# A change to a kernel

A Trainium2 kernel in raw Bass. Each change is traced through the code before it is run; then its result is given, and at the end why.

## The inputs

From the reference program:

~~~python
kernel_name = 'mk_hybrid_d1_jaxref_r8_8fa225'
~~~

The reference program's inputs, by name, type and shape:

~~~text
L0_attn_a_hidden_states: float32 [4, 512, 128]
L0_attn_a_ln1_g: float32 [128]
L0_attn_a_ln1_b: float32 [128]
L0_attn_a_wq: float32 [128, 128]
L0_attn_a_bq: float32 [128]
L0_attn_a_wk: float32 [128, 128]
L0_attn_a_bk: float32 [128]
L0_attn_a_wv: float32 [128, 128]
L0_attn_a_bv: float32 [128]
L0_attn_a_wproj: float32 [128, 128]
L0_attn_a_bproj: float32 [128]
L0_attn_a_ln2_g: float32 [128]
L0_attn_a_ln2_b: float32 [128]
L0_attn_a_w1: float32 [128, 512]
L0_attn_a_b1: float32 [512]
L0_attn_a_w2: float32 [512, 128]
L0_attn_a_b2: float32 [128]
L0_attn_b_Wq: float32 [128, 128]
L0_attn_b_bq: float32 [128]
L0_attn_b_Wk: float32 [128, 128]
L0_attn_b_bk: float32 [128]
L0_attn_b_Wv: float32 [128, 128]
L0_attn_b_bv: float32 [128]
L0_attn_b_Wo: float32 [128, 128]
L0_attn_b_bo: float32 [128]
L0_ffn_W1: float32 [8, 512, 128]
L0_ffn_W2: float32 [8, 128, 512]
L0_ffn_Wr: float32 [8, 128]
~~~

## The kernel

This version passes the check below. Parts that the changes do not touch are left out, as marked.

~~~python
from contextlib import ExitStack
import numpy as np
import concourse.bass as bass
from concourse import mybir
F32 = mybir.dt.float32
BF16 = mybir.dt.bfloat16
I32 = mybir.dt.int32
ALU = mybir.AluOpType
ACT = mybir.ActivationFunctionType
AXX = mybir.AxisListType.X
P = 128
B, S, D = 4, 512, 128
NT = B * S // P
TB = S // P
# ... lines 15 to 25 left out
NU = len(UNITS)
# ... lines 27 to 30 left out
NE, DFF = 8, 512
KF = DFF // P
DA = 4 * D
FA = DA // P
TOP_K = 2
# ... lines 36 to 42 stand in the diff
XROW = D + 2
# ... lines 44 to 49 left out
NC_ = sum(w for _, w in COLS.values())
# ... lines 51 to 94 left out
    def __init__(self, eng, sem, per, base=0):
        self.eng, self.sem, self.per, self.base, self.n = eng, sem, per, base, 0
    def begin(self, turn):
        self.turn, self.n = turn, 0
    def did(self, ins):
        ins.then_inc(self.sem, 1)
        self.n += 1
# ... lines 102 to 107 left out
        self.eng, self.sem, self.n = eng, sem, 0
    def did(self, ins):
        ins.then_inc(self.sem, 1)
        self.n += 1
    def settle(self):
        self.eng.wait_ge(self.sem, self.n)
def program(nc, a, out):
    ctx = ExitStack()
    with ctx:
        def sb(name, shape, dt=F32):
            return ctx.enter_context(nc.sbuf_tensor(name, shape, dt))
        def sem(name):
            return ctx.enter_context(nc.semaphore(name))
        PS = ctx.enter_context(nc.psum_tensor("PS", [P, 8, 512], F32))
        X = sb("X", [P, NT, D])
        CST = sb("CST", [P, NC_])
        def cst(name):
            o, w = COLS[name]
            return CST[:, o:o + w]
# ... lines 127 to 150 left out
        XN, XZ, HZ = (sb(n, [P, TB, D]) for n in ("XN", "XZ", "HZ"))
# ... lines 152 to 178 left out
        GS, GK = sb("GS", [P, 4, NT]), sb("GK", [P, TOP_K, NT])
# ... lines 180 to 186 stand in the diff
        RW = vb[:, small + 2 * NTILE:small + 4 * NTILE].rearrange("p (i t) -> p i t", i=2)
        EID, ROW = sb("EID", [P, NTILE], I32), sb("ROW", [P, NTILE], I32)
        ID = sb("ID", [P, NTILE], I32)
        XS = [nc.dram_tensor(f"XS{f}", (CAP * NE + P, XROW), F32, kind="Internal").ap() for f in range(2)]
        YY = [nc.dram_tensor(f"YY{f}", (NPAIRS, D), F32, kind="Internal").ap() for f in range(2)]
# ... lines 192 to 194 left out
        XG = [xg[:, 4 * XROW * i:4 * XROW * (i + 1)].rearrange("p (t c) -> p t c", c=XROW) for i in range(3)]
        yl = qkm[:, 6400:6400 + B * TB * TOP_K * D * 2].bitcast(F32)
        YL = [yl[:, TB * TOP_K * D * c:TB * TOP_K * D * (c + 1)].rearrange("p (j k d) -> p j k d", j=TB, k=TOP_K)
# ... lines 198 to 205 stand in the diff
                      (VNW[:], PF[:, 0, :], PF[:, 1, :]))
        BM, BS = sb("BM", [P, 2, NW]), sb("BS", [P, 2, NW])
        s = {n: sem(n) for n in (
# ... lines 209 to 214 left out
            "a_v_ps", "a_vh", "a_s", "a_nm", "a_r", "a_st", "a_pf",
# ... lines 216 to 223 stand in the diff
            "out_done")}
# ... lines 225 to 231 stand in the diff
        block = ctx.enter_context(nc.Block())
        @block.sync
        def _(sp):
            def load(dst, src, name):
                sp.dma_start(dst, src).then_inc(s[name], 16)
# ... lines 237 to 262 left out
            sp.wait_ge(s["ld_const"], 16)
            sp.wait_ge(s["ld_w1"], 16)
# ... lines 265 to 289 stand in the diff
                    sp.dma_start(YL[c].rearrange("p j k d -> p j (k d)"), src).then_inc(s[f"f_yl{c}"], 16)
# ... lines 291 to 293 left out
            for b in range(B):
                sp.wait_ge(s["f_x"], B + b + 1)
                sp.dma_start(ov[:, TB * b:TB * b + TB, :], X[:, TB * b:TB * b + TB, :]).then_inc(s["out_done"], 16)
            sp.wait_ge(s["out_done"], 16 * B)
        LD_QK, LD_ROWS, LD_ATTN = 16 * 6, 16 * 10, 16 * 8
        @block.gpsimd
        def _(pool):
# ... lines 301 to 304 left out
            def rstd(k, name, n, c=TB, o=0):
                pool.wait_ge(s[name + "_var"], n)
                nc.gpsimd.tensor_tensor(SM[:, k, o:o + c], VE[:, o:o + c], NHALF[:, o:o + c], ALU.pow) \
                    .then_inc(s[name + "_rstd"], 1)
# ... lines 309 to 318 left out
            nc.gpsimd.tensor_copy(BEFOREB[:], cst("before")).then_inc(s["pool_consts"], 1)
# ... lines 320 to 334 left out
            def unit_bias(turn, u):
                buf = u % 2
                pool.wait_ge(s["a_nm"], 1 + turn * 2 * NU + 2 * u + 2)
                if u >= 2:
                    pool.wait_ge(s["a_st"], 1 + turn * 2 * NU + 2 * (u - 1))
                else:
                    pool.wait_ge(s["a_st"], 1 + turn * 2 * NU)
# ... lines 342 to 356 stand in the diff
            def biases_a(b):
                pool.wait_ge(s["bias_all"], 1)
# ... lines 359 to 420 stand in the diff
        @block.tensor
        def _(pe):
# ... lines 423 to 443 left out
            def project_qk(b, blocks, banks):
                for n in blocks:
# ... lines 446 to 450 left out
                        pe.wait_ge(s["a_qf"], b * 16 + n - 1)
# ... lines 452 to 466 stand in the diff
                        pe.wait_ge(s["a_nm"], 1 + b * 2 * NU + max(0, 2 * u + k - 1) if u else b * 2 * NU)
# ... lines 468 to 473 left out
                        last.then_inc(s["a_s"], 1)
# ... lines 475 to 482 stand in the diff
                    pe.wait_ge(s["a_r"], 1 + b * NU + u + 1)
# ... lines 484 to 494 left out
                def weighted(u):
                    buf = u % 2
                    pe.wait_ge(s["a_vh"], b * 2 * NU + 2 * u + 2)
# ... lines 498 to 505 left out
                def context_t(u):
                    pe.wait_ge(s["a_c"], 1 + b * 2 * NU + 2 * (u + 1))
# ... lines 508 to 523 stand in the diff
                    if 1 <= t <= NU:
# ... lines 525 to 548 left out
            def hidden_a(b, f):
                if f == 0:
                    pe.wait_ge(s["a_ht"], b + 1)
                mm(PS[:, f, :], W1A[:, f * P:f * P + P], HT[:], start=True, stop=True).then_inc(s["a_h_ps"], 1)
            def output_a(b, tiles):
                pe.wait_ge(s["a_h1"], (b + 1) * FA)
                for j in tiles:
                    o = PS[:, 7, j * D:j * D + D]
                    for k in range(FA):
                        last = mm(o, H1[:, k, j * P:j * P + P], W2A[:, k, :], start=k == 0, stop=k == FA - 1)
                if j == TB - 1:
                    last.then_inc(s["a_y_ps"], 1)
# ... lines 561 to 569 stand in the diff
            def logits(f, c):
                bank, o = LG[f][c]
                pe.wait_ge(s["f_ft"], f * B + c + 1)
                if c:
                    pe.wait_ge(s["f_lg"], f * B + c)
                for j in range(TB):
                    last = mm(PS[:, bank, o + j * NE:o + j * NE + NE], FT[:, c % 2, j * P:j * P + P], WRT[:], start=True,
                              stop=True)
                last.then_inc(s["f_lg_ps"], 1)
            def ranks(f, c):
# ... lines 580 to 589 left out
            def experts(f):
                def turned(g):
                    n = f * NGRP + g
                    pe.wait_ge(s[f"f_xg{n % 3}"], 16 * x_got(f, g))
                    if n >= 2:
                        pe.wait_ge(s["f_fhl"], n - 1)
# ... lines 596 to 602 left out
                    last.then_inc(s["f_gt_ps"], 1)
                which = {}
# ... lines 605 to 611 stand in the diff
                    e = bass.ds(which[t], 1)
                    pe.wait_ge(s["f_fhl"], g + 1)
                    if n >= 3:
                        pe.wait_ge(s["f_hf"], n - 2)
# ... lines 616 to 623 left out
                def outputs(t):
# ... lines 625 to 636 left out
                    last.then_inc(s["f_y"], 1)
                def routed(t):
                    c = B - 1
                    if t == 2:
                        route_x_t(f, c)
                    if t == 3:
                        logits(f, c)
                    if t == 6:
                        ranks(f, c)
                turned(0)
                choose(0)
# ... lines 648 to 659 stand in the diff
            pe.wait_ge(s["ones_ready"], 1)
# ... lines 661 to 680 left out
            for i, row in enumerate((BIASROW[:, 0, :], ROWS[:, 3, :], BIASROW[:, 1, :])):
                last = mm(PS[:, 7, D * i:D * i + D], ONES[:], row, start=True, stop=True)
# ... lines 683 to 689 stand in the diff
                project_qk(b + 1, (7, 8), LATER_BANKS)
                h_t(b)
                for f in range(FA):
# ... lines 693 to 697 left out
                pe.wait_ge(s["a_h1"], b * FA + 2)
# ... lines 699 to 718 left out
            def at(w):
                return w // 4, slice(w % 4 * P, w % 4 * P + P)
            def b_x_t(b):
                pe.wait_ge(s["b_xz"], (b + 1) * TB)
                for j in range(TB):
                    last = tr(PS[:, 6, j * P:j * P + P], XZ[:, j, :])
                last.then_inc(s["b_xt_ps"], 1)
            def b_qk(b):
                pe.wait_ge(s["b_xt"], b + 1)
                mm(PS[:, 7, :], WQB[:], XBT, start=True, stop=True).then_inc(s["b_qk_ps"], 1)
                mm(PS[:, 6, :], WKB[:], XBT, start=True, stop=True).then_inc(s["b_qk_ps"], 1)
            def b_scores(b):
                pe.wait_ge(s["b_qk"], (b + 1) * 2)
                for w in range(NW):
                    c = w * P // 2
                    i, cols = at(w)
                    ins = mm(PS[:, i, cols], QB[:, c:c + P], KB[:, c:c + P], start=True, stop=True)
                    if w in (3, NW - 1):
                        ins.then_inc(s["b_s"], 1)
            def b_values(b):
                for w in range(NW):
                    c = w * P // 2
                    i, cols = at(w)
                    ins = mm(PS[:, 2 + i, cols], XBT[:, c:c + P], WVB[:], start=True, stop=True)
                    if w in (3, NW - 1):
                        ins.then_inc(s["b_v_ps"], 1)
            def b_p_t(b):
                for w in range(NW):
                    i, cols = at(w)
                    if w in (0, 4):
                        pe.wait_ge(s["b_pn"], b * 2 + i + 1)
                    ins = tr(PS[:, i, cols], PN[:, w, :])
                    if w in (3, NW - 1):
                        ins.then_inc(s["b_pt_ps"], 1)
            def b_weighted(b):
                pe.wait_ge(s["b_v"], (b + 1) * 2)
                for w in range(NW):
                    if w in (0, 4):
                        pe.wait_ge(s["b_pt"], b * 2 + w // 4 + 1)
                    c = w // 2 * P
                    last = mm(PS[:, 4 + w % 2, c:c + P], VN[:, w, :], PT[:, w, :], start=True, stop=True)
                last.then_inc(s["b_o"], 1)
            def b_output(b):
                pe.wait_ge(s["b_ot"], b + 1)
                for j in range(TB):
                    o = PS[:, 7, j * D:j * D + D]
                    last = mm(o, OT[:, j * P:j * P + P], WOB[:], start=True, stop=True)
                last.then_inc(s["b_y_ps"], 1)
            experts(0)
            b_x_t(0)
# ... lines 769 to 795 stand in the diff
            fn = nc.scalar.activation
# ... lines 797 to 819 left out
            def units(b, steps, last=False):
                def values_out(u):
                    act.wait_ge(s["a_v_ps"], b * NU + u + 1)
                    for w in range(2):
                        rows = slice(64 * w, 64 * w + 64)
# ... lines 825 to 827 left out
                def exponentials(u):
                    buf = u % 2
                    act.wait_ge(s["a_o"], 1 + b * NU + (u - 1 if u >= 2 else 0))
                    for k in range(2):
                        act.wait_ge(s["a_st"], 1 + b * 2 * NU + 2 * u + k + 1)
                        half = slice(512 * k, 512 * k + 512)
                        fn(PF[:, buf, half], PS[:, 2 + k, :], ACT.Exp).then_inc(s["a_pf"], 1)
                def context_out(u):
                    k, odd = UNITS[u]
                    act.wait_ge(s["a_ct_ps"], 1 + b * NU + u + 1)
                    for w in range(2):
                        c = C0[u] + WIN * w
                        fn((CTO if odd else CTE)[:, :, c:c + WIN],
                           PS[64 * w:64 * w + 64, 7, 0:P].rearrange("c (h q) -> c h q", h=2), ACT.Copy) \
                            .then_inc(s["a_ct"], 1)
# ... lines 843 to 850 stand in the diff
# ... lines 851 to 858 left out
            def h_t(b):
                act.wait_ge(s["a_ht_ps"], b + 1)
# ... lines 861 to 864 left out
            def route_x_t(f, c):
                n = f * B + c
                act.wait_ge(s["f_xt_ps"], n + 1)
                if n >= 2:
                    act.wait_ge(s["f_lg_ps"], n - 1)
                fn(FT[:, n % 2, :], PS[:, XT_BANK[f][c], :], ACT.Copy).then_inc(s["f_ft"], 1)
            x_t(0, FIRST_BANKS)
            act.wait_ge(s["bias_ps"], 1)
            fn(BQK3[:, 0, :], PS[:, 7, 0:NG], ACT.Copy, scale=SCALE_A).then_inc(s["bias_ready"], 1)
            fn(BQK3[:, 1, :], PS[:, 7, NG:2 * NG], ACT.Copy).then_inc(s["bias_ready"], 1)
# ... lines 875 to 880 left out
            fn(WRT[:], PS[:, 7, P:P + NE], ACT.Copy).then_inc(s["wr_ready"], 1)
            act.wait_ge(s["ld_rows"], LD_ROWS)
# ... lines 883 to 889 stand in the diff
                for k in range(FA):
# ... lines 891 to 903 left out
            def experts(f):
                def silu(t):
                    n = f * NTILE + t
                    act.wait_ge(s["f_z"], n + 1)
                    if n >= 3:
                        act.wait_ge(s["f_y"], n - 2)
                    fn(HF[n % 3], PS[:, n % 3, :].rearrange("p (k s) -> p k s", k=KF), ACT.Silu).then_inc(s["f_hf"], 1)
                def y_out(y):
# ... lines 912 to 920 stand in the diff
                    if t == 2:
                        route_x_t(f, B - 1)
                    for y, tiles in enumerate(YGROUPS):
# ... lines 924 to 928 left out
                act.wait_ge(s["f_lg"], (f + 1) * B)
                fn(PRE, PR, ACT.Exp).then_inc(s["f_exp"], 1)
            def b_x_t(b):
                act.wait_ge(s["b_xt_ps"], b + 1)
                fn(XBT, PS[:, 6, :], ACT.Copy).then_inc(s["b_xt"], 1)
            def b_qk(b):
                for m, (dst, bank) in enumerate(((QB, 7), (KB, 6))):
                    act.wait_ge(s["b_qk_ps"], b * 2 + m + 1)
                    fn(dst, PS[:, bank, :], ACT.Identity, bias=COLB[:, m:m + 1]).then_inc(s["b_qk"], 1)
# ... lines 938 to 941 left out
            def b_softmax(b):
                act.wait_ge(s["b_m"], b + 1)
                for w in range(NW):
                    cols = slice(w % 4 * P, w % 4 * P + P)
                    fn(PN[:, w, :], PS[:, w // 4, cols], ACT.Exp, scale=SCALE_B, bias=BM[:, 1, w:w + 1],
                       accum_out=BS[:, 0, w:w + 1]).then_inc(s["b_p"], 1)
            def b_values(b):
                for i, ws in enumerate(halves):
                    act.wait_ge(s["b_v_ps"], b * 2 + i + 1)
                    copy_windows(VN, 2 + i, ws, "b_v")
            def b_p_t(b):
                for i, ws in enumerate(halves):
                    act.wait_ge(s["b_pt_ps"], b * 2 + i + 1)
                    copy_windows(PT, i, ws, "b_pt")
# ... lines 956 to 973 stand in the diff
# ... lines 974 to 980 left out
            def variance(st, tile, var, c=TB, o=0):
                at = slice(o, o + c)
# ... lines 983 to 995 left out
            def normalise(dst, tile, r, name, c=TB, o=0):
                for j in range(c):
                    v.tensor_scalar(dst[:, j, :], tile(j), MV[:, o + j, 0:1], SM[:, r, o + j:o + j + 1],
                                    ALU.subtract, ALU.mult).then_inc(s[name], 1)
# ... lines 1000 to 1011 left out
                v.tensor_scalar(VE[:, 0:TB], SM[:, 2, 0:TB], EPS, None, ALU.add).then_inc(s["a_var"], 1)
# ... lines 1013 to 1027 left out
            def one_head(b, m):
                dve.wait_ge(s["a_qk"], 1 + b * 16 + 8 * (m + 1))
                for i in range(4):
                    rows = slice(32 * i, 32 * i + 32)
                    v.tensor_copy(QKM[rows, m, :, i, :], QK[rows, m, :, :]).then_inc(s["a_mask"], 1)
            def units(b, steps, last=False):
# ... lines 1034 to 1040 left out
                def normalised(u):
# ... lines 1042 to 1047 left out
                    for hh in range(2):
                        rows = slice(64 * hh, 64 * hh + 64)
# ... lines 1050 to 1054 left out
                    for hh in range(2):
                        rows = slice(64 * hh, 64 * hh + 64)
# ... lines 1057 to 1059 left out
                for t in steps:
                    if t == 2:
# ... lines 1062 to 1069 stand in the diff
                        input_variance(b + 1)
# ... lines 1071 to 1077 left out
            def residual(b):
                dve.wait_ge(s["a_proj_ps"], 1 + b + 1)
# ... lines 1080 to 1088 left out
            def output_a(b):
# ... lines 1090 to 1094 left out
                dve.wait_ge(s["a_biased"], b * 2 + 2)
# ... lines 1096 to 1112 stand in the diff
                fs.did(v.tensor_copy(hi, XR[f][c]))
                fs.settle()
                fs.did(v.tensor_tensor(lo, XR[f][c], hi, ALU.subtract))
            def route_choose(f, c):
# ... lines 1117 to 1119 left out
                dve.wait_ge(s["f_lg_ps"], f * B + c + 1)
# ... lines 1121 to 1124 left out
                v.tensor_tensor(PR[:, js], lg, each(GS[:, 0, js]), ALU.subtract).then_inc(s["f_lg"], 1)
# ... lines 1126 to 1146 left out
            def route_place(f, c):
# ... lines 1148 to 1155 left out
                v.tensor_tensor(CNT[:, f, c + 1], CNT[:, f, c], PS[:, bank, o + n:o + n + NE], ALU.add).then_inc(s["f_rk"], 1)
# ... lines 1157 to 1163 left out
            def route_table(f, phase):
                c, t0, t1 = PHASES[phase]
                final, n = phase == len(PHASES) - 1, t1 - t0
                dve.wait_ge(s["f_rk"], f * B + c)
                tiles, experts = (lambda x: x.unsqueeze(2).to_broadcast([P, n, NE]),
# ... lines 1169 to 1183 left out
                fs.did(v.tensor_tensor_scan(end, cst("pad")[:, 0:NE], mine, 0.0, ALU.max, ALU.add))
# ... lines 1185 to 1199 left out
                if f:
                    dve.wait_ge(s["f_z"], f * NTILE)
                v.tensor_scalar(EID[:, ts], oe, 1.0, 1.0, ALU.max, ALU.subtract).then_inc(s["f_table"], 1)
                fs.settle()
                v.tensor_scalar(ROW[:, ts], rw[:, 1], float(CAP * NE), None, ALU.min).then_inc(s["f_table"], 1)
                if not final:
                    fs.did(v.tensor_tensor(TA[:, 5], mine, end, ALU.subtract))
# ... lines 1207 to 1213 stand in the diff
                fs.did(v.tensor_tensor(SEL, TOP, PRE.unsqueeze(1).to_broadcast([P, TOP_K, NT, NE]), ALU.mult))
# ... lines 1215 to 1217 left out
                fs.did(v.tensor_tensor(GS[:, 1, :], GK[:, 0], GK[:, 1], ALU.add))
                fs.settle()
# ... lines 1220 to 1225 stand in the diff
            input_normalised(0)
# ... lines 1227 to 1246 left out
            for i, r in enumerate((2, 4)):
                v.tensor_tensor(BIASROW[:, i, :], PS[0:1, 6, D * i:D * i + D], ROWS[:, r, :], ALU.add) \
# ... lines 1249 to 1260 stand in the diff
                    if n == 7:
                        one_head(b + 1, 0)
                one_head(b + 1, 1)
# ... lines 1264 to 1287 stand in the diff
                def turned(g):
                    n, w = f * NGRP + g, P * len(GROUPS[g])
                    dve.wait_ge(s["f_gt_ps"], n + 1)
                    src = PS[:, 6 + n % 2, :].bitcast(BF16).rearrange("p (h s) -> p h s", h=2)
                    v.tensor_copy(FHL[n % 3][:, :, 0:w], src[:, :, 0:w]).then_inc(s["f_fhl"], 1)
                def identities(g):
                    n, ts = f * NGRP + g, slice(GROUPS[g][0], GROUPS[g][-1] + 1)
# ... lines 1295 to 1301 stand in the diff
                    fs.did(v.tensor_tensor(NEQ[:, ts], XG[n % 3][:, 0:w, D + 1], OE[:, ts], ALU.not_equal))
# ... lines 1303 to 1322 stand in the diff
                route_gates(f)
# ... lines 1324 to 1338 left out
            def b_variance(b):
                bi.begin(b)
                variance(bi, lambda j: X[:, TB * b + j, :], "b_var")
                bi.end()
            def b_normalised(b):
                dve.wait_ge(s["b_rstd"], b + 1)
                normalise(XZ, lambda j: X[:, TB * b + j, :], 0, "b_xz")
            halves = (slice(0, 4), slice(4, NW))
            def b_max(b):
# ... lines 1348 to 1356 left out
            def b_divide(b):
# ... lines 1358 to 1367 left out
            def b_context(b):
                dve.wait_ge(s["b_o"], b + 1)
                bs.did(v.tensor_copy(OT, PS[:, 4, :]))
                bs.settle()
                mid = slice(P // 2, S - P // 2)
                v.tensor_tensor(OT[:, mid], OT[:, mid], PS[:, 5, 0:S - P], ALU.add).then_inc(s["b_ot"], 1)
                bs.end()
            def b_output(b):
                dve.wait_ge(s["b_y_ps"], b + 1)
                dve.wait_ge(s["b_biased"], b + 1)
                xs = X[:, bass.ds(TB * b, TB), :]
                v.tensor_tensor(xs, PS[:, 7, :].rearrange("p (j d) -> p j d", d=D), xs, ALU.add).then_inc(s["b_x"], 1)
# ... lines 1380 to 1386 left out
            b_variance(1)
            combine(0, 2)
# ... lines 1389 to 1426 stand in the diff
PREFIX = {"a": "L0_attn_a_", "b": "L0_attn_b_", "f": "L0_ffn_"}
# ... lines 1428 to 1432 left out
def kernel(**inputs):
# ... lines 1434 to 1437 left out
    for name, given in INPUTS:
        arr = np.ascontiguousarray(inputs[given])
        arrays["in_" + name] = arr
        args[name] = nc.dram_tensor("in_" + name, arr.shape, F32, kind="ExternalInput").ap()
    arrays["in_cst"] = constants()
    args["cst"] = nc.dram_tensor("in_cst", (P, NC_), F32, kind="ExternalInput").ap()
# ... lines 1444 to 1447 left out
~~~

## The check

Each version is built for the chip and then run in the instruction-level simulator with its race detector on. The run must end, and the outputs must be finite and agree with the reference within bounds. A version can fail by a data race, a semaphore race, a deadlock, NaN or inf, wrong values, a read of memory that it has not written, or a refusal by the build. The simulator fills memory that was never written with NaN and refuses most reads of bytes that still belong to an earlier tile.

## Change 1, to the kernel above

~~~diff
--- before.py
+++ after.py
@@ -36,7 +36,10 @@
 NPAIRS = B * S * TOP_K
 CAP = B * S
 NTILE = NPAIRS // P + NE - 1
-PHASES = [(B - 1, 0, 16), (B, 16, NTILE)]
+PHASES = [(2, 0, 8), (3, 8, 16), (B, 16, NTILE)]
+NPH = len(PHASES)
+NY = 4
+PIECE = CAP * NE // P // 16
 GROUPS = [list(range(g, min(g + 4, NTILE))) for g in range(0, NTILE, 4)]
 NGRP = len(GROUPS)
 YGROUPS = [list(range(g, g + 4)) for g in range(0, NTILE - 3, 4)] + [[NTILE - 3, NTILE - 2], [NTILE - 1]]
@@ -180,7 +183,7 @@
         MB = sb("MB", [P, B, TB * NE], BF16)
         CNT, SLOT = sb("CNT", [P, 2, B + 1, NE]), sb("SLOT", [P, TOP_K, NT], I32)
         BEFOREB, ONESB, IDENTB = (sb(n, [P, P], BF16) for n in ("BEFOREB", "ONESB", "IDENTB"))
-        TA, USED = sb("TA", [P, 7, NE]), sb("USED", [P, NE + 1])
+        TA, USED = sb("TA", [P, 8, NE]), sb("USED", [P, NE + 1])
         USED0 = sb("USED0", [P, 1])
         small = 11 * one + 2 * many
         OE, NEQ = (vb[:, small + NTILE * i:small + NTILE * (i + 1)] for i in range(2))
@@ -198,8 +201,8 @@
               for c in range(B)]
         w2r = W2R[:].rearrange("p e f -> p (e f)")
         HF = [w2r[:, 512 * i:512 * i + 512].rearrange("p (k s) -> p k s", k=KF) for i in range(3)]
-        YS = [w2r[:, 3072 + 512 * i:3072 + 512 * i + 512].rearrange("p (t d) -> p t d", d=D) for i in range(2)]
-        XR = [XZ[:], HZ[:], XZ[:], XZ[:]], [x[:, 0:2].rearrange("p j k d -> p (j k) d") for x in YL]
+        YS = [w2r[:, 1536 + 512 * i:1536 + 512 * i + 512].rearrange("p (t d) -> p t d", d=D) for i in range(NY)]
+        XR = [HZ[:], HZ[:], HZ[:], XZ[:]], [x[:, 0:2].rearrange("p j k d -> p (j k) d") for x in YL]
         XBT, QB, KB, OT = (H1[:, i, :] for i in range(4))
         window = "p (w c) -> p w c"
         VN, PN, PT = (x.rearrange(window, c=P)[:, 0:NW, :] for x in
@@ -216,8 +219,8 @@
             "a_o", "a_c", "a_ct_ps", "a_ct", "a_proj_ps", "a_res2", "a_hz", "a_ht_ps",
             "a_ht", "a_h_ps", "a_h1", "a_y_ps", "a_x",
             "f_steps", "f_xz", "f_xt_ps", "f_ft", "f_lg_ps", "f_lg", "f_m", "f_rk_ps", "f_rk", "f_slot", "f_exp", "f_table",
-            "a_var", "a_rstd", "f_var", "f_rstd", "b_var", "b_rstd", "pad_done", "xd_ready", "f_sent0", "f_sent1", "f_xg0", "f_xg1", "f_xg2",
-            "f_gt_ps", "f_fhl", "f_id", "f_z", "f_hf", "f_y", "f_ys", "f_ysent0", "f_ysent1",
+            "a_var", "a_rstd", "f_var", "f_rstd", "b_var", "b_rstd", "pad0", "pad1", "xd_ready", "f_sent0", "f_sent1", "f_sent2", "f_xg0", "f_xg1", "f_xg2",
+            "f_gt_ps", "f_fhl", "f_id", "f_z", "f_hf", "f_y", "f_ys", "f_ysent0", "f_ysent1", "f_ysent2", "f_ysent3",
             "f_yl0", "f_yl1", "f_yl2", "f_yl3", "f_x",
             "b_max_steps", "b_steps", "b_in_steps", "b_xz", "b_xt_ps", "b_xt", "b_qk_ps", "b_qk", "b_s", "b_m", "b_p", "b_pn",
             "b_pt_ps", "b_pt", "b_v_ps", "b_v", "b_o", "b_ot", "b_y_ps", "b_x",
@@ -225,7 +228,11 @@
         ctx.enter_context(nc.allow_non_contiguous_dma(reason="small columns of biases"))
         def y_sent(q, f, upto):
             return sum(len(YGROUPS[y]) for h in range(2) for y in range(len(YGROUPS))
-                       if (h * len(YGROUPS) + y) % 2 == q and h * len(YGROUPS) + y < f * len(YGROUPS) + upto)
+                       if (h * len(YGROUPS) + y) % NY == q and h * len(YGROUPS) + y < f * len(YGROUPS) + upto)
+        def wait_sent(eng, f, upto=NPH):
+            for i, (c, _, _) in enumerate(PHASES[:upto]):
+                n = c - (PHASES[i - 1][0] if i else 0)
+                eng.wait_ge(s[f"f_sent{i}"], 16 * TOP_K * TB * n * (f + 1))
         def x_got(f, g):
             n = f * NGRP + g
             return sum(len(GROUPS[m % NGRP]) for m in range(n % 3, n + 1, 3))
@@ -265,25 +272,28 @@
             sp.wait_ge(s["ld_w2"], 16)
             for f in range(2):
                 rows = XS[f].rearrange("(n p) c -> p n c", p=P)
-                sp.dma_start(rows, cst("pad").unsqueeze(1).to_broadcast([P, CAP * NE // P + 1, XROW])) \
-                    .then_inc(s["pad_done"], 16)
+                for i in range(16):
+                    sp.wait_ge(s["a_st"], 1 + (16 + 3 * i if f else i))
+                    at = slice(PIECE * i, PIECE * i + PIECE + (i == 15))
+                    n = at.stop - at.start
+                    sp.dma_start(rows[:, at, :], cst("pad").unsqueeze(1).to_broadcast([P, n, XROW])) \
+                        .then_inc(s[f"pad{f}"], 16)
             def experts(f):
                 for g, tiles in enumerate(GROUPS):
                     n = f * NGRP + g
                     if g == 0:
                         sp.wait_ge(s["a_st"], 1 + B * 2 * NU)
-                        sp.wait_ge(s["f_table"], 4 * f + 2)
-                        sp.wait_ge(s["f_sent0"], 16 * TOP_K * TB * (B - 1) * (f + 1))
-                    if tiles[0] == PHASES[1][1]:
-                        sp.wait_ge(s["f_table"], 4 * f + 4)
-                        sp.wait_ge(s["f_sent1"], 16 * TOP_K * TB * (f + 1))
+                    for i, (_, t0, _) in enumerate(PHASES):
+                        if tiles[0] == t0:
+                            sp.wait_ge(s["f_table"], 2 * (NPH * f + i + 1))
+                            wait_sent(sp, f, i + 1)
                     if n >= 3:
                         sp.wait_ge(s["f_gt_ps"], n - 2)
                         sp.wait_ge(s["f_id"], n - 2)
                     for i in tiles:
                         row = sp.value_load(ROW[0:1, i:i + 1], min_val=0, max_val=CAP * NE)
                         sp.dma_start(XG[n % 3][:, i % 4, :], XS[f][bass.ds(row, P), :]).then_inc(s[f"f_xg{n % 3}"], 16)
-                for q in range(2):
+                for q in range(NY):
                     sp.wait_ge(s[f"f_ysent{q}"], 16 * y_sent(q, f, len(YGROUPS)))
                 for c in range(B):
                     src = YY[f].rearrange("(c j p k) d -> c p j (k d)", c=B, j=TB, k=TOP_K)[c]
@@ -342,15 +352,14 @@
                 nc.gpsimd.tensor_tensor(
                     R[:, buf], NM[:, buf].unsqueeze(2).to_broadcast([P, NH, WIN]),
                     I64B[:].unsqueeze(1).to_broadcast([P, NH, WIN]), ALU.mult).then_inc(s["a_r"], 1)
-            def units(b, last=False):
+            def units(b):
                 for t in range(NU):
                     unit_bias(b, t)
-                    if last:
-                        routed(t)
-                    if not last and t == 4:
+                    if b < B - 1 and t == 4:
                         rstd(0, "a", b * 2 + 3)
-                    if not last and t == 5:
+                    if b < B - 1 and t == 5:
                         rstd(1, "a", b * 2 + 4)
+                    routed(b, t)
             def biased(dst, r, name):
                 nc.gpsimd.tensor_tensor(dst, dst, BIAS[:, r:r + 1, :].to_broadcast([P, TB, D]), ALU.add) \
                     .then_inc(s[name], 1)
@@ -359,62 +368,90 @@
                 pool.wait_ge(s["a_xn"], (b + 1) * TB)
                 biased(XN[:], 0, "a_biased")
                 biased(X[:, bass.ds(TB * b, TB), :], 1, "a_biased")
-            def routed(t):
-                if t in (2, 3, 4):
-                    rstd(0, "f", t - 1, o=TB * (t - 2))
-                if t == 5:
-                    biases_a(B - 1)
-                if t == 6:
-                    dispatch(0, 0, (0, 1))
-            with pool.Fori(0, B - 1) as b:
-                units(b)
-                biases_a(b)
-                rstd(0, "h", b + 1, o=TB)
+            def routed(b, t):
+                if b and t == 2:
+                    rstd(0, "f", b, o=2 * TB)
+                if b == B - 1 and t == 3:
+                    biases_a(b)
+                if b in (1, 2) and t == 7:
+                    dispatch(0, b - 1, (0,))
+                if b in (2, 3) and t < 7:
+                    dispatch(0, b - 2, (t + 1,))
+                if b == B - 1 and t >= 6:
+                    dispatch(0, b - 1, (t - 6,))
             def dispatch(f, c, parts=range(TOP_K * TB)):
                 if f == 0 and c == 0 and parts[0] == 0:
                     pool.wait_ge(s["wt_ps"], NE)
                     nc.gpsimd.tensor_copy(XD[:, :, D], cst("tok2")).then_inc(s["xd_ready"], 1)
                     pool.wait_ge(s["xd_ready"], 1)
-                    pool.wait_ge(s["pad_done"], 16 * 2)
+                    pool.wait_ge(s["pad0"], 16 * 16)
+                if f == 1 and c == 0 and parts[0] == 0:
+                    pool.wait_ge(s["pad1"], 16 * 16)
                 pool.wait_ge(s["f_slot"], f * B + c + 1)
                 for i in parts:
                     k, j = i // TB, TB * c + i % TB
                     to = bass.IndirectOffsetOnAxis(ap=SLOT[:, k, j:j + 1], axis=0)
                     pool.indirect_dma_start(out=XS[f], out_offset=to, in_=XD[:, j, :], in_offset=None) \
-                        .then_inc(s["f_sent1" if c == B - 1 else "f_sent0"], 16)
+                        .then_inc(s[f"f_sent{max(0, c - 1)}"], 16)
             def send_back(f):
                 for y, tiles in enumerate(YGROUPS):
                     n = f * len(YGROUPS) + y
+                    if y < 2:
+                        for i in range(4 * y, 4 * y + 4):
+                            pool.wait_ge(s["f_z"], f * NTILE + 7 + i)
+                            dispatch(f, B - 1, (i,))
                     pool.wait_ge(s["f_ys"], n + 1)
                     pool.wait_ge(s["f_id"], f * NGRP + tiles[-1] // 4 + 1)
                     for i, t in enumerate(tiles):
                         to = bass.IndirectOffsetOnAxis(ap=ID[:, t:t + 1], axis=0)
-                        pool.indirect_dma_start(out=YY[f], out_offset=to, in_=YS[n % 2][:, i, :], in_offset=None,
+                        pool.indirect_dma_start(out=YY[f], out_offset=to, in_=YS[n % NY][:, i, :], in_offset=None,
                                                 bounds_check=NPAIRS - 1, oob_is_err=False) \
-                            .then_inc(s[f"f_ysent{n % 2}"], 16)
-            units(B - 1, last=True)
-            dispatch(0, 0, range(2, TOP_K * TB))
-            dispatch(0, 1)
+                            .then_inc(s[f"f_ysent{n % NY}"], 16)
+            for b in range(B):
+                units(b)
+                if b < B - 1:
+                    biases_a(b)
+                    rstd(0, "h", b + 1, o=TB)
+            c = B - 2
+            pool.wait_ge(s["a_proj_ps"], 1 + B)
+            dispatch(0, c, (2,))
             rstd(0, "h", B, o=TB)
-            dispatch(0, 2)
-            rstd(0, "f", B, o=TB * (B - 1))
-            dispatch(0, B - 1)
+            dispatch(0, c, (3,))
+            pool.wait_ge(s["a_h_ps"], B * FA - 2)
+            dispatch(0, c, (4, 5))
+            pool.wait_ge(s["a_h_ps"], B * FA)
+            dispatch(0, c, (6, 7))
+            rstd(0, "f", B, o=2 * TB)
             send_back(0)
-            with pool.Fori(0, B) as b:
-                rstd(0, "b", b + 1)
+            def b_bias(b):
                 pool.wait_ge(s["b_xz"], (b + 1) * TB)
-                biased(X[:, bass.ds(TB * b, TB), :], 2, "b_biased")
-            for c in range(B - 1):
-                rstd(0, "f", B + c + 1, o=TB * c)
-            rstd(0, "f", 2 * B, o=TB * (B - 1))
-            for c in range(B):
-                dispatch(1, c)
+                biased(X[:, TB * b:TB * b + TB, :], 2, "b_biased")
+            rstd(0, "b", 1)
+            b_bias(0)
+            rstd(0, "b", 2)
+            b_bias(1)
+            rstd(0, "b", 3)
+            b_bias(2)
+            rstd(0, "f", B + 1, o=2 * TB)
+            rstd(0, "b", 4)
+            b_bias(3)
+            rstd(0, "f", B + 2, o=2 * TB)
+            dispatch(1, 0, range(4))
+            pool.wait_ge(s["b_ot"], 3)
+            dispatch(1, 0, range(4, 8))
+            rstd(0, "f", B + 3, o=2 * TB)
+            dispatch(1, 1, range(4))
+            pool.wait_ge(s["b_ot"], 4)
+            dispatch(1, 1, range(4, 8))
+            dispatch(1, 2, range(2))
+            rstd(0, "f", 2 * B, o=2 * TB)
+            dispatch(1, 2, range(2, 8))
             send_back(1)
         FIRST_BANKS = (5, (4, 5) * 8)
         LATER_BANKS = (0, (1, 0) * 2 + (4, 5) * 6)
         EARLY = 4
-        XT_BANK = ((6, 6, 6, 3), (6, 6, 6, 3))
-        LG = [(7, 256), (7, 256), (7, 256), (3, 0)], [(2, 0), (2, 0), (2, 0), (3, 0)]
+        XT_BANK = ((6, 6, 6, 3), (2, 2, 2, 3))
+        LG = [(7, 256), (7, 256), (7, 256), (3, 0)], [(3, 0)] * 4
         RK = [(7, 384), (7, 384), (7, 384), (3, 0)], [(3, 0)] * 4
         POOL_CONSTS, QK_WEIGHTS = 14, 8
         NWT = 2 * NE
@@ -452,15 +489,15 @@
                     m, g, h = n // 8, n // 2 % 4, n % 2
                     mm(PS[:, banks[1][n], 0:HALF], WQK3[:, m, g, :], XT[:, h * HALF:(h + 1) * HALF],
                        start=True, stop=True).then_inc(s["a_qk_ps"], 1)
-            def routed(t):
-                if 4 <= t <= 6:
-                    route_x_t(0, t - 4)
-                if 5 <= t <= 8:
-                    pe.wait_ge(s["a_ct"], 1 + (B - 1) * 2 * NU + 2 * (t - 3))
-                if 6 <= t <= 8:
-                    ranks(0, t - 6)
-                if 5 <= t <= 7:
-                    logits(0, t - 5)
+            def routed(b, t):
+                if t == 4:
+                    route_x_t(0, b - 1)
+                if t in (5, 6):
+                    pe.wait_ge(s["a_ct"], 1 + b * 2 * NU + 2 * (t - 3))
+                if t == 5:
+                    logits(0, b - 1)
+                if t == 6:
+                    ranks(0, b - 1)
             def units(b, steps, last=False):
                 def scores(u):
                     for k in range(2):
@@ -475,8 +512,8 @@
                 def values(u):
                     if u:
                         pe.wait_ge(s["a_vh"], b * 2 * NU + 2 * u)
-                    if last and 4 <= u <= 6:
-                        pe.wait_ge(s["f_ft"], u - 3)
+                    if b and u == 4:
+                        pe.wait_ge(s["f_ft"], b)
                     mm(PS[:, 6, 0:D], XT[:, C0[u]:C0[u] + P], WVP[:], start=True, stop=True) \
                         .then_inc(s["a_v_ps"], 1)
                 def scores_t(u):
@@ -508,16 +545,16 @@
                     pe.wait_ge(s["a_ct"], 1 + b * 2 * NU + 2 * u)
                     if u == 0:
                         pe.wait_ge(s["a_res2"], 1 + b)
-                    if last and 5 <= u + 3 <= 7:
-                        pe.wait_ge(s["f_lg"], u - 1)
-                    if last and 6 <= u + 3 <= 8:
-                        pe.wait_ge(s["f_rk"], u - 2)
+                    if b and u + 3 == 5:
+                        pe.wait_ge(s["f_lg"], b)
+                    if b and u + 3 == 6:
+                        pe.wait_ge(s["f_rk"], b)
                     tr(PS[:, 7, 0:P], C[:, u % 2].rearrange("q w c -> q (w c)")).then_inc(s["a_ct_ps"], 1)
                 for t in steps:
                     if t == 0:
                         pe.wait_ge(s["a_mask"], (b + 1) * 8)
-                    if last:
-                        routed(t)
+                    if b:
+                        routed(b, t)
                     if t < NU:
                         scores(t)
                         values(t)
@@ -561,9 +598,9 @@
             def route_x_t(f, c):
                 pe.wait_ge(s["f_xz"], f * NT + (c + 1) * TB)
                 if f == 0 and c < B - 1:
-                    pe.wait_ge(s["a_vh"], (B - 1) * 2 * NU + 2 * (c + 4))
-                elif c:
-                    pe.wait_ge(s["f_ft"], f * B + c)
+                    pe.wait_ge(s["a_vh"], (c + 1) * 2 * NU + 2 * 4)
+                if f == 1 and c < B - 1:
+                    pe.wait_ge(s["b_v"], (c + 2) * 2)
                 for j in range(TB):
                     last = tr(PS[:, XT_BANK[f][c], j * P:j * P + P], XR[f][c][:, j, :])
                 last.then_inc(s["f_xt_ps"], 1)
@@ -605,7 +642,7 @@
                 def choose(t):
                     for i, (_, t0, _) in enumerate(PHASES):
                         if t == t0:
-                            pe.wait_ge(s["f_table"], 4 * f + 2 * i + 2)
+                            pe.wait_ge(s["f_table"], 2 * (NPH * f + i + 1))
                     which[t] = pe.value_load(EID[0:1, t:t + 1], min_val=0, max_val=NE - 1)
                 def hidden(t):
                     n, g = f * NTILE + t, f * NGRP + t // 4
@@ -648,12 +685,12 @@
                 for t in range(NTILE + 2):
                     if t < NTILE:
                         hidden(t)
-                    if t + 1 < NTILE:
-                        choose(t + 1)
                     if t < NTILE and t % 4 == 0 and t // 4 + 1 < NGRP:
                         turned(t // 4 + 1)
                     if t >= 2:
                         outputs(t - 2)
+                    if t + 1 < NTILE:
+                        choose(t + 1)
                     routed(t)
             pe.wait_ge(s["ld_const"], 16)
             x_t(0, FIRST_BANKS)
@@ -683,7 +720,7 @@
             last.then_inc(s["bias_all_ps"], 1)
             units(0, (0, 1))
             pe.wait_ge(s["bias_all"], 1)
-            with pe.Fori(0, B - 1) as b:
+            for b in range(B - 1):
                 units(b, range(2, NU + 3))
                 project_qk(b + 1, (4, 5, 6), LATER_BANKS)
                 project(b)
@@ -769,27 +806,26 @@
             b_qk(0)
             b_scores(0)
             b_values(0)
-            with pe.Fori(0, B - 1) as b:
-                b_x_t(b + 1)
-                pe.wait_ge(s["b_x"], 1 + b)
-                b_qk(b + 1)
+            for b in range(B):
+                if b < B - 1:
+                    b_x_t(b + 1)
+                    pe.wait_ge(s["b_x"], 1 + b)
+                    b_qk(b + 1)
                 b_p_t(b)
                 b_weighted(b)
-                b_scores(b + 1)
+                if b:
+                    route_x_t(1, b - 1)
+                if b < B - 1:
+                    b_scores(b + 1)
+                if b:
+                    logits(1, b - 1)
                 b_output(b)
-                b_values(b + 1)
-            route_x_t(1, 0)
-            b_p_t(B - 1)
-            b_weighted(B - 1)
-            logits(1, 0)
-            route_x_t(1, 1)
-            b_output(B - 1)
-            ranks(1, 0)
-            logits(1, 1)
-            route_x_t(1, 2)
-            ranks(1, 1)
-            logits(1, 2)
-            ranks(1, 2)
+                if b:
+                    ranks(1, b - 1)
+                if b < B - 1:
+                    if b:
+                        pe.wait_ge(s["f_rk"], B + b)
+                    b_values(b + 1)
             experts(1)
         @block.scalar
         def _(act):
@@ -843,8 +879,8 @@
                 for t in steps:
                     if t == 3:
                         act.wait_ge(s["a_proj_ps"], 1 + b)
-                    if last and 4 <= t <= 6:
-                        route_x_t(0, t - 4)
+                    if b and t == 4:
+                        route_x_t(0, b - 1)
                     if t < NU:
                         values_out(t)
                     if 1 <= t <= NU:
@@ -883,7 +919,7 @@
             units(0, (0, 1))
             act.wait_ge(s["bias_all_ps"], 1)
             fn(BIAS, PS[:, 7, 0:3 * D].rearrange("p (r d) -> p r d", d=D), ACT.Copy).then_inc(s["bias_all"], 1)
-            with act.Fori(0, B - 1) as b:
+            for b in range(B - 1):
                 units(b, range(2, NU + 3))
                 qk_out(b + 1, range(4, 9), LATER_BANKS)
                 h_t(b)
@@ -912,9 +948,9 @@
                     m = f * len(YGROUPS) + y
                     w = len(YGROUPS[y])
                     act.wait_ge(s["f_y"], f * NTILE + YGROUPS[y][-1] + 1)
-                    if m >= 2:
-                        act.wait_ge(s[f"f_ysent{m % 2}"], 16 * y_sent(m % 2, f, y - 1))
-                    fn(YS[m % 2][:, 0:w, :], PS[:, 4 + m % 2, 0:w * D].rearrange("p (t d) -> p t d", d=D), ACT.Copy) \
+                    if m >= NY:
+                        act.wait_ge(s[f"f_ysent{m % NY}"], 16 * y_sent(m % NY, f, y - NY + 1))
+                    fn(YS[m % NY][:, 0:w, :], PS[:, 4 + m % 2, 0:w * D].rearrange("p (t d) -> p t d", d=D), ACT.Copy) \
                         .then_inc(s["f_ys"], 1)
                 for t in range(NTILE):
                     silu(t)
@@ -956,18 +992,16 @@
             experts(0)
             b_x_t(0)
             b_qk(0)
-            with act.Fori(0, B - 1) as b:
+            for b in range(B):
                 b_softmax(b)
-                b_x_t(b + 1)
+                if b < B - 1:
+                    b_x_t(b + 1)
                 b_values(b)
-                b_qk(b + 1)
+                if b < B - 1:
+                    b_qk(b + 1)
                 b_p_t(b)
-            b_softmax(B - 1)
-            b_values(B - 1)
-            route_x_t(1, 0)
-            b_p_t(B - 1)
-            for c in range(1, B - 1):
-                route_x_t(1, c)
+                if b:
+                    route_x_t(1, b - 1)
             experts(1)
         @block.vector
         def _(dve):
@@ -1062,8 +1096,8 @@
                         st.begin(b)
                     if t < NU:
                         maxima(t)
-                    if last:
-                        routed(t)
+                    if b:
+                        routed(b, t)
                     if 2 <= t:
                         normalised(t - 2)
                     if not last and t == 4:
@@ -1096,17 +1130,16 @@
                 v.tensor_tensor(xs, xs, RES2[:], ALU.add).then_inc(s["a_x"], 1)
             fs = Chain(dve, s["f_steps"])
             def route_variance(f, c):
-                variance(fs, lambda j: X[:, TB * c + j, :], "f_var", o=TB * c)
+                variance(fs, lambda j: X[:, TB * c + j, :], "f_var", o=2 * TB)
             def route_normalised(f, c):
                 dve.wait_ge(s["f_rstd"], f * B + c + 1)
-                if f == 0 and c >= 2:
-                    dve.wait_ge(s["f_xt_ps"], c)
-                normalise(XR[f][c], lambda j: X[:, TB * c + j, :], 0, "f_xz", o=TB * c)
+                if f == 0 and c < B - 1:
+                    dve.wait_ge(s["a_ht_ps"], c + 1)
+                normalise(XR[f][c], lambda j: X[:, TB * c + j, :], 0, "f_xz", o=2 * TB)
             def route_split(f, c):
                 dve.wait_ge(s["f_xz"], f * NT + (c + 1) * TB)
                 if f:
-                    dve.wait_ge(s["f_sent0"], 16 * TOP_K * TB * (B - 1))
-                    dve.wait_ge(s["f_sent1"], 16 * TOP_K * TB)
+                    wait_sent(dve, 0)
                 elif c == 0:
                     dve.wait_ge(s["wt_ps"], NE)
                 hi, lo = (XD[:, TB * c:TB * c + TB, 64 * h:64 * h + 64].bitcast(BF16) for h in range(2))
@@ -1207,7 +1240,10 @@
                     fs.settle()
                     fs.did(v.scalar_tensor_tensor(TA[:, 6], TA[:, 5], float(n), mine, ALU.add, ALU.min))
                     fs.settle()
-                    fs.did(v.tensor_scalar(USED[:, 0:NE], TA[:, 6], 0.0, None, ALU.max))
+                    if phase:
+                        fs.did(v.scalar_tensor_tensor(USED[:, 0:NE], TA[:, 6], 0.0, USED[:, 0:NE], ALU.max, ALU.add))
+                    else:
+                        fs.did(v.tensor_scalar(USED[:, 0:NE], TA[:, 6], 0.0, None, ALU.max))
             def route_gates(f):
                 dve.wait_ge(s["f_exp"], f + 1)
                 fs.settle()
@@ -1220,6 +1256,21 @@
                 fs.did(v.reciprocal(GS[:, 2, :], GS[:, 1, :]))
                 fs.settle()
                 fs.did(v.tensor_tensor(GK[:], GK[:], GS[:, 2, :].unsqueeze(1).to_broadcast([P, TOP_K, NT]), ALU.mult))
+            def routed(b, t):
+                c = b - 1
+                if t == 2:
+                    dve.wait_ge(s["a_x"], b)
+                    route_variance(0, c)
+                if t == 3:
+                    route_normalised(0, c)
+                if t == 4:
+                    route_split(0, c)
+                if t == 5:
+                    route_choose(0, c)
+                if t == 6:
+                    route_place(0, c)
+                if t == 7 and b >= 2:
+                    route_table(0, b - 2)
             dve.wait_ge(s["ld_x"], 16)
             input_variance(0)
             input_second_variance(0)
@@ -1249,12 +1300,14 @@
                     .then_inc(s["bias_row"], 1)
             dve.wait_ge(s["ld_x_rest"], 16)
             units(0, (0, 1))
-            with dve.Fori(0, B - 1) as b:
+            for b in range(B - 1):
                 units(b, range(2, NU + 2))
                 for n in range(7):
                     split_qk(b + 1, n)
                 residual(b)
                 input_once_normalised(b + 1)
+                if b:
+                    dve.wait_ge(s["f_xt_ps"], b)
                 residual_normalised(b)
                 for n in range(7, 16):
                     split_qk(b + 1, n)
@@ -1264,24 +1317,10 @@
                 ps.end()
                 units(b + 1, (0, 1))
                 output_a(b)
-            def routed(t):
-                if t == 2:
-                    dve.wait_ge(s["a_x"], B - 1)
-                if 3 <= t <= 5:
-                    route_normalised(0, t - 3)
-                if 4 <= t <= 6:
-                    route_split(0, t - 4)
-                if 2 <= t <= 4:
-                    route_variance(0, t - 2)
-                if 6 <= t <= 8:
-                    dve.wait_ge(s["f_lg_ps"], min(t - 4, B - 1))
-                    route_place(0, t - 6)
-                if 5 <= t <= 7:
-                    route_choose(0, t - 5)
             units(B - 1, range(2, NU + 2), last=True)
             residual(B - 1)
+            dve.wait_ge(s["f_xt_ps"], B - 1)
             residual_normalised(B - 1)
-            route_table(0, 0)
             output_a(B - 1)
             dve.wait_ge(s["a_x"], B)
             def experts(f):
@@ -1295,7 +1334,7 @@
                     w = len(GROUPS[g])
                     if f and g == 0:
                         dve.wait_ge(s["f_id"], NGRP)
-                        for q in range(2):
+                        for q in range(NY):
                             dve.wait_ge(s[f"f_ysent{q}"], 16 * y_sent(q, 0, len(YGROUPS)))
                     dve.wait_ge(s[f"f_xg{n % 3}"], 16 * x_got(f, g))
                     fs.settle()
@@ -1303,20 +1342,18 @@
                     fs.settle()
                     v.tensor_tensor(ID[:, ts], NEQ[:, ts], XG[n % 3][:, 0:w, D], ALU.add).then_inc(s["f_id"], 1)
                 c = B - 1
-                if f == 0:
-                    route_variance(f, c)
+                route_variance(f, c)
                 turned(0)
                 identities(0)
                 turned(1)
                 identities(1)
-                if f == 0:
-                    route_normalised(f, c)
+                route_normalised(f, c)
                 route_split(f, c)
                 route_choose(f, c)
                 turned(2)
                 identities(2)
                 route_place(f, c)
-                route_table(f, 1)
+                route_table(f, 2)
                 for g in range(3, NGRP):
                     turned(g)
                     identities(g)
@@ -1389,38 +1426,31 @@
             combine(0, 3)
             dve.wait_ge(s["f_x"], B)
             b_max(0)
-            def b_turn(b, ahead):
-                b_normalised(b + 1)
+            for b in range(B):
+                if b < B - 1:
+                    b_normalised(b + 1)
+                if b:
+                    dve.wait_ge(s["b_x"], 1 + b)
+                    route_variance(1, b - 1)
                 b_divide(b)
-                ahead()
+                if b:
+                    route_normalised(1, b - 1)
+                if b < B - 2:
+                    b_variance(b + 2)
+                if b:
+                    route_split(1, b - 1)
                 b_context(b)
-                b_max(b + 1)
+                if b < B - 1:
+                    b_max(b + 1)
+                if b:
+                    route_choose(1, b - 1)
                 b_output(b)
-            with dve.Fori(0, B - 2) as b:
-                b_turn(b, lambda: b_variance(b + 2))
-            dve.wait_ge(s["b_x"], 1 + B - 2)
-            b_turn(B - 2, lambda: route_variance(1, 0))
-            dve.wait_ge(s["b_x"], B)
-            route_normalised(1, 0)
-            route_variance(1, 1)
-            b_divide(B - 1)
-            route_normalised(1, 1)
-            route_variance(1, 2)
-            b_context(B - 1)
-            route_normalised(1, 2)
-            for c in range(B - 1):
-                route_split(1, c)
-            b_output(B - 1)
-            route_choose(1, 0)
+                if b:
+                    route_place(1, b - 1)
+                if b == 2:
+                    route_table(1, 0)
             dve.wait_ge(s["b_x"], 1 + B)
-            route_variance(1, B - 1)
-            route_place(1, 0)
-            route_choose(1, 1)
-            route_normalised(1, B - 1)
-            route_place(1, 1)
-            route_choose(1, 2)
-            route_place(1, 2)
-            route_table(1, 0)
+            route_table(1, 1)
             experts(1)
             for c in range(B):
                 combine(1, c)
~~~

### Trace

1. The diff, in order.
 - `PHASES` goes from two to three entries; `NPH`, `NY = 4` and `PIECE` are new.
 - `TA` gains a row. `YS` becomes four buffers in `w2r`. `XR[0]` uses `HZ` for chunks 0 to 2.
 - Semaphores: `pad0/1` replace `pad_done`; `f_sent2`, `f_ysent2` and `f_ysent3` are added. `y_sent` takes modulo `NY`; `wait_sent` is new.
 - Sync: the padding is cut into 16 pieces paced by `a_st`; group loads wait per phase.
 - Pool: routing of chunks 0 to 2 is spread over batches 1 to 3; chunk 3's dispatch moves into `send_back`, paced by `f_z`; loops are unrolled.
 - Tensor: f=0 routing runs in each batch; f=1 uses banks 2 and 3; `choose` moves after `turned` and `outputs`.
 - Scalar and Vector: matching moves, `o=2 * TB`, and `USED` accumulates.

2. Constants. NTILE = 32 + 7 = 39, so NGRP = 10, and `YGROUPS` has 9 + 2 = 11 entries. PIECE = 16384/128/16 = 8; fifteen pieces of 8 and one of 9 make 129 blocks, which is the 16512 rows of `XS`. The line defining NU is left out. `t == 7` on Pool and the pad wait 1 + 16 + 45 = 62 fit NU = 8, where `a_st` ends at 65.

3. Do the phases have enough full tiles? After two chunks there are 2048 pairs, or 16 tiles' worth; eight experts lose at most 7 in flooring, so at least 9 against the 8 needed. After three chunks it is at least 17 against 16. Phase starts 0, 8 and 16 are all group starts. `f_table` gains 2 per phase and `2 * (NPH * f + i + 1)` matches. The `USED` update reads `TA[:, 6]` after `fs.settle()`, so the operands have landed. The lines forming `mine` are left out.

4. `HZ` reuse: can `route_normalised(0, c)` overwrite a live `HZ`? It waits `a_ht_ps >= c + 1`, the transpose of batch c. The next `residual_normalised(b)` waits `f_xt_ps >= b`, the transpose of chunk b-1. Both directions are ordered.

5. Shared statistics at `o=2 * TB`: Vector waits `f_rstd` before normalising, then `f_xz` in `route_split` before the next `route_variance`. Pool cannot overwrite `SM` early, because its next `f_var` follows that wait.

6. `YS`: elements 1536 to 3584 of `w2r` lie above `HF` (0 to 1536) and below the old end of 4096. For m = 4, `y_sent(0, 0, 1)` counts group 0, four tiles, so the wait is 64, which is exactly what has been issued on that semaphore by then. For m = 11 (f=1, y=0) it counts groups 3 and 7. The Trainium skill's DMA page warns that two transfers in flight on one semaphore can fill a partial count; here each wait takes all that was issued.

7. Banks in batch b >= 1. At step 4 bank 6 is guarded by `a_vh >= 16b + 8`, and `values(4)` waits `f_ft >= b`. At step 5 logits enter bank 7 after `a_ct >= 1 + 16b + 4`; `context_t(2)` waits `f_lg >= b`. At step 6 ranks follow `a_ct` +6; `context_t(3)` waits `f_rk >= b`. Vector reaches `route_choose` after `maxima(5)`, whose scores Tensor issues before that context wait, so there is no cycle here. `wt_ps` is now needed in batch 1; its increments are on left-out lines.

8. Layer b. `route_x_t(1, b-1)` takes bank 2 after `b_v >= (b+1)*2`. Logits and ranks share bank 3; `f_rk >= B + b` stands before `b_values(b+1)` for b = 1 and 2. For chunk 3, `route_table(1, 1)` waits `f_rk >= 7` on Vector before the normalise that releases the next transpose. This part is ordered.

9. Chunk 3's dispatch in f=0. Pool, in `send_back`, runs `for i in range(4 * y, 4 * y + 4)`: `pool.wait_ge(s["f_z"], f * NTILE + 7 + i)` and then `dispatch(f, B - 1, (i,))`. For y = 0 the waits are 7, 8, 9, 10; for y = 1 they are 11, 12, 13, 14. The eighth scatter is therefore issued only after `f_z` reaches 14. How many tiles is that? Scalar's `silu(t)` reads all of bank n%3 at `f_z >= n + 1`, and `route_table` for f=1 waits `f * NTILE`; so `f_z` counts one per hidden tile, and 14 means `hidden(13)` has finished.

10. Who needs the eighth scatter? Sync, at group 4 (`tiles[0] == 16`, phase index 2), runs `wait_sent(sp, f, 3)`. For i = 2, n = 4 - 3 = 1, so it waits `f_sent2 >= 16 * 2 * 4 = 128`. Chunk 3 maps to `f_sent{max(0, 2)}` and has 8 scatters of 16, so 128 needs all eight. Group 4's loads are issued after that.

11. Who needs group 4? Tensor's loop does `hidden(t)`, then, when `t % 4 == 0`, `turned(t // 4 + 1)`, then `outputs(t - 2)` and `choose(t + 1)`.
 - t = 0: `hidden(0)`, `f_z` = 1, then `turned(1)`.
 - t = 4: `f_z` = 5, then `turned(2)`.
 - t = 8: `f_z` = 9, then `turned(3)`, whose group 3 (tiles 12 to 15) belongs to phase 1 and needs no chunk 3.
 - t = 12: `hidden(12)`, `f_z` = 13, then `turned(4)`. It waits `f_xg1 >= 16 * x_got(0, 4)`; groups 1 and 4 give 8 tiles, so 128. Group 1 alone gives 64.

12. Can anything break the ring? Tensor stands in `turned(4)` until group 4 lands; Sync holds group 4 until `f_sent2` is 128; Pool holds scatter i = 7 until `f_z` is 14; `f_z` stops at 13 because `hidden(13)` follows `turned(4)` in Tensor's program order. A wait on the queue holds everything after it, and the matmul behind it cannot overtake: the TensorE page allows only weight loads to be pulled ahead, with matmuls in program order. Seven scatters give `f_sent2` at most 112. No other printed line dispatches chunk 3 of f=0, and `range(2, TOP_K * TB)` style bulk calls are gone from Pool.

13. Could the wait be met by a different reading of the offset? i = 6 needs 13 and is met by `hidden(12)`. Only i = 7 is past the line, and it is past by one on every schedule, since these are fixed counts. In the version before, `dispatch(0, B - 1)` came ahead of `send_back(0)` and had no `f_z` wait, so the ring is new. The moved `choose` does not matter to it: `choose(13)` also comes after `turned(4)`.

14. Weighing. The places in steps 3 to 8 close on the printed lines; what rests on left-out lines, such as those forming `mine`, hidden aliases and `wt_ps`, stays open. Steps 9 to 12 give a cycle over Tensor, Pool and Sync in the first expert pass that no timing avoids. The forecast is a hang at Tensor's `turned(4)` with `f_z` at 13.

Verdict before the run: it deadlocks (chance of passing: 4 in 100).

### Result

The version deadlocked.

~~~text
DeadlockException: Deadlock detected!
simulate(): machine quiescent with 6 timeline(s) still parked — deadlock:
  Core 0: PE waits for SP, SP waits for PL, PL waits for PE.
  Core 0: PE is stuck at I-5047 (EventSemaphore, just before kernel.py:639): f_xg1 (Sem185) is 64 and must be >= 128. SP I-397 (DMACopy, kernel.py:295) would add 16, but comes 5 instructions after I-383, where SP is stuck; 22 more instructions would add to it.
  Core 0: SP is stuck at I-383 (EventSemaphore, just before kernel.py:294): f_sent2 (Sem183) is 112 and must be >= 128. PL I-1640 (DMACopy, kernel.py:394) would add 16, but comes 2 instructions after I-1637, where PL is stuck; 8 more instructions would add to it.
  Core 0: PL is stuck at I-1637 (EventSemaphore, just before kernel.py:394): f_z (Sem190) is 13 and must be >= 14. PE I-5147 (Matmult, kernel.py:659) would add 1, but comes 40 instructions after I-5047, where PE is stuck; 64 more instructions would add to it.
  Core 0: DVE is stuck at I-14004 (TensorCopy, kernel.py:1331): f_gt_ps (Sem187) is 4 and must be >= 5. PE I-5055 (Matmult, kernel.py:639) would add 1, but comes 8 instructions after I-5047, where PE is stuck; 15 more instructions would add to it.
  Core 0: ACT is stuck at I-12238 (EventSemaphore, just before kernel.py:946): f_z (Sem190) is 13 and must be >= 14. PE I-5147 (Matmult, kernel.py:659) would add 1, but comes 40 instructions after I-5047, where PE is stuck; 64 more instructions would add to it.
~~~

## Trying a fix

Steps 9 to 12 found it. PE's `f_xg1` 64 of 128 is `turned(4)`, SP's `f_sent2` 112 of 128 is seven scatters, and PL's `f_z` 13 of 14 is scatter i = 7. Pacing must end at 13, so every wait moves down one tile, for both passes.

~~~diff
--- before.py
+++ after.py
@@ -399,5 +399,5 @@
                     if y < 2:
                         for i in range(4 * y, 4 * y + 4):
-                            pool.wait_ge(s["f_z"], f * NTILE + 7 + i)
+                            pool.wait_ge(s["f_z"], f * NTILE + 6 + i)
                             dispatch(f, B - 1, (i,))
                     pool.wait_ge(s["f_ys"], n + 1)
~~~

The waits become 6 to 13, and `hidden(12)` supplies 13 before Tensor enters `turned(4)`; the same holds 39 higher in the second pass. `dispatch` still waits for `f_slot`, so the earlier scatter reads finished slots. No semaphore or buffer is added. The remaining risk is what the hang hid: the four `YS` buffers, the last phase of the table and the rerouted second layer, which rest partly on left-out lines. On the printed lines their waits close. Chance of passing: 80 in 100.

The patched version passed the check.

The run confirms that the lowered waits let both passes end; the patched version was not run on a chip. The patch cures the fault, with no tile of slack: the last wait equals the count reached before `turned(4)`. "Pacing must end at 13" is too strict, since 13 is only the upper bound. Pacing stays, one tile earlier; `send_back` serves both passes, so no other place needs mending.

## Why change 1 failed

The rule, from the code and the message, is that the increment a wait needs must not lie behind another wait that needs that wait met. Before the change, both passes issued chunk 3's scatters ahead of `send_back` with no wait on tile progress. A chip would hang too (not run): the Trainium skill's hang page names unsatisfiable semaphore waits as a cause, and matmuls stay in program order.

The trace in hindsight. Steps 9 to 12 decided it. One false aside in step 12: "style bulk calls are gone from Pool". Pool still has `dispatch(1, 2, range(2, 8))` and other range calls; what is gone is such calls for f = 0, and none concerned chunk 3, whose bulk call was `dispatch(0, B - 1)`. The ring argument is untouched. Step 1's "f=0 routing runs in each batch" is false of batch 0: Tensor calls `routed(b, t)` only under `if b:`, and chunk 3 is routed in the expert pass.

Step 2 is also wrong that the line defining NU is left out: `NU = len(UNITS)` is printed, and it is `UNITS` that is left out. NU = 8 in steps 2 and 7 was therefore inferred, and step 7's order of scores before the context wait rests on partly unseen code; step 3 left `mine` open. The pass of the patched version, with those parts unaltered, shows only that they brought no fault in the simulator's run.

To carry over. When a producer's transfers are paced by a consumer's progress count, take each wait of the consumer that needs some of those transfers, directly or through another engine, and compare the last pacing value among them with the count the consumer can reach before that wait.
